# Quantised convolutions, a two-way state-space scan and a top-two expert mixture

A Trainium2 kernel in Tile, and a series of changes to it. Each change is traced through the code, then its result is given.

Two quantised 3×3 convolutions run first: VectorE, ScalarE and GpSimd build padded bf16 inputs, TensorE accumulates the taps in PSUM, and the results go through DRAM as `o1_d` and `y_d`. The second half treats the images in pairs and cuts the work into generators `part_a` to `part_e2`: layer norms, projections and a short convolution, decay exponents, masked decay products, gated outputs, routing and experts. `weave` advances these generators at the times listed in `T`, so that one round mixes the stages of several pairs. Tile pools with a few slots per tag hold the intermediates, the PSUM tags share eight banks, and Tile orders the reads and writes that conflict. `behind` adds issue edges on ScalarE that keep the silu and the exponential table functions apart.

## The kernel

This version passes the check below.

~~~python
from contextlib import ExitStack
import concourse.bass as bass
import concourse.tile as tile
from concourse import mybir
from concourse.masks import make_identity
from concourse._compat import with_exitstack
F32 = mybir.dt.float32
BF16 = mybir.dt.bfloat16
AF = mybir.ActivationFunctionType
ALU = mybir.AluOpType
AX = mybir.AxisListType
P = 128
NT = 256
EPS = 1e-5
MAGIC = 12582912.0
NLEV = 15.0
NH = 4
HD = 64
DI = NH * HD
DC = DI + 2 * 64
NE = 8
BIG = 1e38
LNMIN = 2.0 ** -60
G = 4
@with_exitstack
def kernel_body(ctx: ExitStack, tc: tile.TileContext, a: dict):
    from concourse import bass_isa
    nc = tc.nc
    x_d, out_d = a["x"], a["out"]
    B = x_d.shape[0]
    NP = B // 2
    NG = B // G
    PSUM = bass.MemoryType.PSUM
    x_c = x_d.rearrange("b c s -> c b s")
    out_c = out_d.rearrange("b c s -> c b s")
    const = ctx.enter_context(tc.tile_pool(name="const", bufs=1))
    wts = ctx.enter_context(tc.tile_pool(name="wts", bufs=1))
    dram = ctx.enter_context(tc.tile_pool(name="dram", bufs=1, space=bass.MemoryType.DRAM))
    o1_d = [dram.tile([P, 2, NT], F32, name=f"o1_{i}", tag=f"o1_{i}") for i in range(NP)]
    y_d = [dram.tile([P, 2, NT], F32, name=f"y_{i}", tag=f"y_{i}") for i in range(NP)]
    g_d = [dram.tile([NE, 4 * P], F32, name=f"gd_{i}", tag=f"gd_{i}") for i in range(4)]
    parts_d = [
        dram.tile([2 * G, 3, NH, 2, 3, P], BF16, name=f"parts_{i}", tag=f"parts_{i}") for i in range(2)
    ]
    ident = const.tile([P, P], F32, name="ident")
    make_identity(nc, ident)
    identb = const.tile([P, P], BF16, name="identb")
    nc.vector.tensor_copy(identb, ident)
    ones = const.tile([P, P], F32, name="ones")
    nc.gpsimd.memset(ones, 1.0)
    def mask(t, chan, step, base):
        nc.gpsimd.affine_select(
            out=t, in_=ones, pattern=[[step, P]], compare_op=ALU.is_ge, fill=0.0,
            base=base, channel_multiplier=chan,
        )
    sums = [const.tile([P, 2, P], F32, name=f"sums{d}") for d in range(2)]
    mask(sums[0][:, 0, :], -1, 1, 0)
    mask(sums[0][:, 1, :], 1, -1, -1)
    mask(sums[1][:, 0, :], 1, -1, 0)
    mask(sums[1][:, 1, :], -1, 1, -1)
    for d in range(2):
        nc.vector.tensor_scalar(sums[d][:, 1, :], sums[d][:, 1, :], -1.0, None, ALU.mult)
    blocks = [[(0, 0), (0, 1), (1, 1)], [(1, 0), (1, 1), (0, 0)]]
    mhalf = const.tile([P, 8], F32, name="mhalf")
    nc.gpsimd.memset(mhalf, -0.5)
    euler = const.tile([P, 4], F32, name="euler")
    nc.gpsimd.memset(euler, 2.718281828459045)
    desc = const.tile([P, NE], F32, name="desc")
    for e in range(NE):
        nc.gpsimd.memset(desc[:, e : e + 1], float(NE - e))
    heads = const.tile([P, NH], F32, name="heads")
    triple = const.tile([P, G], F32, name="triple")
    nc.gpsimd.memset(heads, 0.0)
    nc.gpsimd.memset(triple, 0.0)
    for m in range(G):
        for q in range(3):
            for t in (3 + 4 * q, 15 + 4 * q):
                nc.gpsimd.affine_select(
                    out=heads, in_=heads, pattern=[[-1, NH]], compare_op=ALU.not_equal,
                    fill=-1.0, base=-(32 * m + t), channel_multiplier=1,
                )
            nc.gpsimd.affine_select(
                out=triple[:, m : m + 1], in_=triple[:, m : m + 1], pattern=[[0, 1]], compare_op=ALU.not_equal,
                fill=1.0, base=-(32 * m + q), channel_multiplier=1,
            )
    def vec(name, ap):
        t = const.tile([P, 1], F32, name=name)
        nc.sync.dma_start(t, ap.unsqueeze(1))
        return t
    def row(name, ap):
        t = const.tile([P, ap.shape[0]], F32, name=name)
        nc.sync.dma_start(t, ap.partition_broadcast(P))
        return t
    gam1, bet1 = vec("gam1", a["L0_conv_gamma1"]), vec("bet1", a["L0_conv_beta1"])
    gam2, bet2 = vec("gam2", a["L0_conv_gamma2"]), vec("bet2", a["L0_conv_beta2"])
    def rsqrt_eps(out, var, eps):
        nc.vector.tensor_scalar(out, var, eps, None, ALU.add)
        n = out.shape[1]
        half = mhalf[:, :n] if n <= 8 else mhalf[:, 0:1].to_broadcast([P, n])
        nc.gpsimd.tensor_tensor(out, out, half, ALU.pow)
    CROSS, DIAGONAL = [1, 3, 4, 5, 7], [0, 2, 4, 6, 8]
    def conv_weights(parts, how, setup, w_d, pat, taps, tag):
        w = setup.tile([P, 9, P], F32, name=f"w_{tag}", tag="w")
        nc.sync.dma_start(w, w_d)
        t = setup.tile([P, 9, P], F32, name=f"t_{tag}", tag="t")
        nc.scalar.activation(t, w, AF.Tanh)
        mx = setup.tile([P, 1], F32, name=f"mx_{tag}", tag="mx")
        nc.vector.tensor_reduce(mx, t, AX.XY, ALU.max, apply_absolute_value=True)
        am = setup.tile([P, 1], F32, name=f"am_{tag}", tag="am")
        nc.gpsimd.partition_all_reduce(am, mx, P, bass_isa.ReduceOp.max)
        yield
        nc.vector.tensor_scalar(am, am, 2.0, None, ALU.mult)
        rm = setup.tile([P, 1], F32, name=f"rm_{tag}", tag="rm")
        nc.vector.reciprocal(rm, am)
        nc.vector.tensor_scalar(t, t, rm, 0.5, ALU.mult, ALU.add)
        nc.vector.tensor_scalar(t, t, NLEV, MAGIC, ALU.mult, ALU.add)
        nc.vector.tensor_scalar(t, t, MAGIC, 2.0, ALU.subtract, ALU.mult)
        nc.vector.scalar_tensor_tensor(
            w, t, -NLEV, pat.unsqueeze(2).to_broadcast([P, 9, P]), ALU.add, ALU.mult
        )
        nc.scalar.copy(parts[:, :, 0, :], w)
        yield
        nc.vector.tensor_tensor(t, w, parts[:, :, 0, :], ALU.subtract)
        nc.vector.tensor_reduce(mx, t, AX.XY, ALU.max, apply_absolute_value=True)
        nc.gpsimd.partition_all_reduce(am, mx, P, bass_isa.ReduceOp.max)
        nc.vector.tensor_scalar(am, am, 0.0, 2.0, ALU.not_equal, ALU.mult)
        for tap in range(9):
            if tap not in taps:
                nc.vector.scalar_tensor_tensor(am, pat[:, tap : tap + 1], 0.0, am, ALU.not_equal, ALU.max)
        nc.vector.tensor_copy(how, am)
        nc.scalar.copy(parts[:, :, 1, :], t)
        nc.gpsimd.tensor_tensor(w, t, parts[:, :, 1, :], ALU.subtract)
        nc.scalar.copy(parts[:, :, 2, :], w)
    def quantise(q, hp):
        nc.vector.tensor_scalar(q, q, 0.0, NLEV, ALU.max, ALU.min)
        nc.vector.tensor_scalar(
            hp[:, :, 1:17, 1:17], q.rearrange("p b (h w) -> p b h w", w=16), MAGIC, MAGIC, ALU.add, ALU.subtract
        )
    def conv3x3(ps, hp, wq, taps, nq):
        passes = [(tap, q) for tap in taps for q in range(nq)]
        for n, (tap, q) in enumerate(passes):
            dy, dx = tap // 3, tap % 3
            nc.tensor.matmul(
                ps, wq[:, tap, q, :], hp[:, :, dy : dy + 16, dx : dx + 16],
                start=(n == 0), stop=(n == len(passes) - 1),
            )
    def by_weights(how, phase, taps):
        some = nc.values_load(how[0:1, 0:1], min_val=0, max_val=2)
        with tc.If(some > 0) as cmp:
            with tc.If(some > 1) as cmp2:
                phase(range(9), 3)
            with cmp2.Else():
                phase(range(9), 1)
        with cmp.Else():
            phase(taps, 1)
    wz = wts.tile([P, 2, DI], F32, name="wz")
    wdt = wts.tile([P, P], F32, name="wdt")
    wx = [wts.tile([P, DC], F32, name=f"wx{d}") for d in range(2)]
    cw = wts.tile([P, 2, 3, 4], F32, name="cw")
    cb = wts.tile([P, 2, 3], F32, name="cb")
    dcol = wts.tile([P, 2, 2], F32, name="dcol")
    wo = [wts.tile([P, 2, P], F32, name=f"wo{d}") for d in range(2)]
    aneg = wts.tile([P, 2, G, NH, 2], F32, name="aneg")
    dtb = wts.tile([P, 2, G, NH, 2], F32, name="dtb")
    rw = wts.tile([P, P], F32, name="rw")
    ew = wts.tile([P, NE, P], F32, name="ew")
    ares = const.tile([P, B], F32, name="ares")
    bres = const.tile([P, B], F32, name="bres")
    how1 = const.tile([P, 1], mybir.dt.int32, name="how1")
    how2 = const.tile([P, 1], mybir.dt.int32, name="how2")
    pat1, pat2 = row("pat1", a["L0_conv_pat1"]), row("pat2", a["L0_conv_pat2"])
    rb = row("rb", a["L1_ffn_router_b"])
    sc2 = const.tile([P, 1], F32, name="sc2")
    bi2 = const.tile([P, 1], F32, name="bi2")
    def padded(pool):
        ts = []
        for k in range(4):
            t = pool.tile([P, 2, 18, 18], BF16, name=f"hpad{k}", bufs=1)
            nc.gpsimd.memset(t, 0.0)
            ts.append(t)
        return ts
    w2s = ExitStack()
    w2p = w2s.enter_context(tc.tile_pool(name="w2p", bufs=1, side="right"))
    wq2 = w2p.tile([P, 9, 3, P], BF16, name="wq2")
    ress = ExitStack()
    res = ress.enter_context(tc.tile_pool(name="res", bufs=1))
    with tc.tile_pool(name="w1p", bufs=1) as w1p:
        grp = w1p.tile([P, P], F32, name="grp")
        nc.gpsimd.affine_select(
            out=grp, in_=ones, pattern=[[-4, 32], [0, 4]], compare_op=ALU.is_ge, fill=0.0,
            base=0, channel_multiplier=1,
        )
        nc.gpsimd.affine_select(
            out=grp, in_=grp, pattern=[[4, 32], [0, 4]], compare_op=ALU.is_ge, fill=0.0,
            base=3, channel_multiplier=-1,
        )
        nc.vector.tensor_scalar(grp, grp, 0.25, None, ALU.mult)
        onec = w1p.tile([P, P], F32, name="onec")
        nc.gpsimd.memset(onec, 1.0 / P)
        sc1 = w1p.tile([P, B], F32, name="sc1")
        bi1 = w1p.tile([P, B], F32, name="bi1")
        wq1 = w1p.tile([P, 9, 3, P], BF16, name="wq1")
        o1st = w1p.tile([P, NP, 6], F32, name="o1st")
        with tc.tile_pool(name="setup1", bufs=1) as setup, tc.tile_pool(
            name="psa", bufs=1, space=PSUM
        ) as psa:
            weights = conv_weights(wq1, how1, setup, a["L0_conv_w1"], pat1, CROSS, "c1")
            next(weights)
            xr = []
            for i in range(NP):
                t = res.tile([P, 2, NT], F32, name=f"xr{i}", tag=f"xr{i}")
                nc.sync.dma_start(t, x_c[:, 2 * i : 2 * i + 2, :])
                xr.append(t)
            bst = setup.tile([P, B, 6], F32, name="bst")
            def tb(name):
                return setup.tile([P, B], F32, name=name)
            mean, var, dm, gm, dev, qv, ga = (tb(n) for n in ("mean", "var", "dm", "gm", "dev", "qv", "ga"))
            for c in range(4):
                of = slice(c * B // 4, (c + 1) * B // 4)
                for b in range(B)[of]:
                    nc.vector.bn_stats(bst[:, b, :], xr[b // 2][:, b % 2, :])
                mean_, var_, dm_, gm_, dev_, qv_, ga_ = (t[:, of] for t in (mean, var, dm, gm, dev, qv, ga))
                nc.vector.tensor_tensor(mean_, bst[:, of, 1], bst[:, of, 4], ALU.add)
                nc.vector.tensor_scalar(mean_, mean_, 0.5, None, ALU.mult)
                nc.vector.tensor_tensor(dm_, bst[:, of, 1], bst[:, of, 4], ALU.subtract)
                nc.vector.tensor_tensor(dm_, dm_, dm_, ALU.mult)
                nc.vector.tensor_tensor(var_, bst[:, of, 2], bst[:, of, 5], ALU.add)
                nc.vector.tensor_scalar(dm_, dm_, 0.25, None, ALU.mult)
                nc.vector.scalar_tensor_tensor(var_, var_, 1.0 / NT, dm_, ALU.mult, ALU.add)
                gm_ps = psa.tile([P, B // 4], F32, name=f"gm_ps{c}", tag="gm_ps", bufs=2)
                nc.tensor.matmul(gm_ps, grp, mean_, start=True, stop=True)
                nc.vector.tensor_copy(gm_, gm_ps)
                nc.vector.tensor_tensor(dev_, mean_, gm_, ALU.subtract)
                nc.vector.tensor_tensor(qv_, dev_, dev_, ALU.mult)
                nc.vector.tensor_tensor(qv_, qv_, var_, ALU.add)
                gv_ps = psa.tile([P, B // 4], F32, name=f"gv_ps{c}", tag="gv_ps", bufs=2)
                nc.tensor.matmul(gv_ps, grp, qv_, start=True, stop=True)
                rsqrt_eps(ga_, gv_ps, EPS)
                nc.vector.scalar_tensor_tensor(bres[:, of], gm_, -1.0, ga_, ALU.mult, ALU.mult)
                nc.vector.tensor_scalar(ares[:, of], ga_, 1.0, None, ALU.add)
                nc.vector.tensor_tensor(dev_, dev_, ga_, ALU.mult)
                nc.vector.tensor_tensor(var_, var_, ga_, ALU.mult)
                nc.vector.tensor_tensor(var_, var_, ga_, ALU.mult)
                if c != 1:
                    next(weights, None)
            bm = setup.tile([P, 1], F32, name="bm")
            nc.vector.tensor_reduce(bm, dev, AX.X, ALU.add)
            nc.vector.tensor_scalar(bm, bm, 1.0 / B, None, ALU.mult)
            nc.vector.tensor_scalar(dev, dev, bm, None, ALU.subtract)
            nc.vector.tensor_tensor(dev, dev, dev, ALU.mult)
            nc.vector.tensor_tensor(var, var, dev, ALU.add)
            bv = setup.tile([P, 1], F32, name="bv")
            nc.vector.tensor_reduce(bv, var, AX.X, ALU.add)
            nc.vector.tensor_scalar(bv, bv, 1.0 / B, None, ALU.mult)
            rs = setup.tile([P, 1], F32, name="rs")
            rsqrt_eps(rs, bv, EPS)
            nc.vector.tensor_scalar(rs, rs, gam1, NLEV, ALU.mult, ALU.mult)
            b15 = setup.tile([P, 1], F32, name="b15")
            nc.vector.tensor_scalar(b15, bet1, NLEV, None, ALU.mult)
            nc.vector.tensor_scalar(sc1, ga, rs, None, ALU.mult)
            nc.vector.tensor_scalar(bi1, bres, bm, rs, ALU.subtract, ALU.mult)
            nc.vector.tensor_scalar(bi1, bi1, b15, None, ALU.add)
        def second_weights(setup, psw):
            def centre(w, n):
                ps = psw.tile([P, 512], F32, name="cm", tag="cm")
                nc.tensor.matmul(ps[:, :n], onec, w, start=True, stop=True)
                nc.vector.tensor_tensor(w, w, ps[:, :n], ALU.subtract)
            def spread(w, bias, n):
                nc.vector.scalar_tensor_tensor(w, bias, 1.0 / P, w, ALU.mult, ALU.add)
            nc.gpsimd.memset(rw, 0.0)
            nc.gpsimd.memset(wdt, 0.0)
            nc.sync.dma_start(rw[:, :NE], a["L1_ffn_router_w"])
            nc.sync.dma_start(ew, a["L1_ffn_expert_w"].rearrange("e d c -> d e c"))
            eb = setup.tile([P, NE, P], F32, name="eb")
            nc.sync.dma_start(eb, a["L1_ffn_expert_b"].partition_broadcast(P))
            centre(rw[:, :NE], NE)
            spread(rw[:, :NE], rb, NE)
            for k in range(2):
                part = ew[:, 4 * k : 4 * k + 4, :].rearrange("p e c -> p (e c)")
                centre(part, 512)
                spread(part, eb[:, 4 * k : 4 * k + 4, :].rearrange("p e c -> p (e c)"), 512)
            yield
            for d, pre in enumerate(("L1_attn_fwd_", "L1_attn_bwd_")):
                ip = a[pre + "in_proj"]
                nc.sync.dma_start(wz[:, d, :], ip[:, 0:DI])
                halves = [(DI, 0), (DI + 64, 64)] if d == 0 else [(DI + 64, 0), (DI, 64)]
                with nc.allow_non_contiguous_dma(reason="a few columns"):
                    nc.sync.dma_start(wdt[:, d * NH : (d + 1) * NH], ip[:, DI + DC : DI + DC + NH])
                    nc.sync.dma_start(wx[d][:, 0:DI], ip[:, DI : 2 * DI])
                    nc.sync.dma_start(
                        cw[:, d, 0:2, :], a[pre + "conv_w"][0:DI, :].rearrange("(n p) k -> p n k", p=P)
                    )
                    nc.sync.dma_start(cb[:, d, 0:2], a[pre + "conv_b"][0:DI].rearrange("(n p) -> p n", p=P))
                    for c, at in halves:
                        nc.sync.dma_start(wx[d][:, DI + at : DI + at + 64], ip[:, DI + c : DI + c + 64])
                        nc.sync.dma_start(cw[at : at + 64, d, 2, :], a[pre + "conv_w"][c : c + 64, :])
                        nc.sync.dma_start(cb[at : at + 64, d, 2:3], a[pre + "conv_b"][c : c + 64].unsqueeze(1))
                for into, of in ((dtb, "dt_bias"), (aneg, "A_log")):
                    few = setup.tile([P, NH], F32, name=f"few_{of}{d}", tag=f"few_{of}")
                    nc.sync.dma_start(few, a[pre + of].partition_broadcast(P))
                    for m in range(G):
                        nc.vector.tensor_copy(into[:, d, m], few.unsqueeze(2).to_broadcast([P, NH, 2]))
                for h in range(NH):
                    nc.sync.dma_start(
                        dcol[64 * (h % 2) : 64 * (h % 2) + 64, d, h // 2 : h // 2 + 1],
                        a[pre + "D"][h : h + 1].partition_broadcast(64),
                    )
                nw = setup.tile([P, 2], F32, name=f"nw{d}", tag="nw")
                with nc.allow_non_contiguous_dma(reason="256 words"):
                    nc.sync.dma_start(nw, a[pre + "norm_w"].rearrange("(k p) -> p k", p=P))
                nc.sync.dma_start(wo[d], a[pre + "out_proj"].rearrange("(k p) c -> p k c", p=P))
                for k in range(2):
                    nc.vector.tensor_scalar(wo[d][:, k, :], wo[d][:, k, :], nw[:, k : k + 1], None, ALU.mult)
            nc.scalar.activation(aneg, aneg, AF.Exp)
            nc.vector.tensor_scalar(aneg, aneg, -1.0, None, ALU.mult)
            yield
            yield from conv_weights(wq2, how2, setup, a["L0_conv_w2"], pat2, DIAGONAL, "c2")
        def conv1(taps, nq):
            with tc.tile_pool(name="pb", bufs=3) as pb, tc.tile_pool(
                name="psb", bufs=4, space=PSUM
            ) as psb, tc.tile_pool(name="setup2", bufs=1) as setup, tc.tile_pool(
                name="psw", bufs=2, space=PSUM
            ) as psw:
                hpads = padded(pb)
                weights = second_weights(setup, psw)
                def quantised(i):
                    q = pb.tile([P, 2, NT], F32, name=f"q1_{i}", tag="q")
                    b = 2 * i
                    nc.scalar.activation(
                        q[:, 0, :], xr[i][:, 0, :], AF.Identity, bias=bi1[:, b : b + 1], scale=sc1[:, b : b + 1]
                    )
                    nc.gpsimd.tensor_scalar(
                        q[:, 1, :], xr[i][:, 1, :], sc1[:, b + 1 : b + 2], bi1[:, b + 1 : b + 2], ALU.mult, ALU.add
                    )
                    quantise(q, hpads[i % 4])
                quantised(0)
                quantised(1)
                for i in range(NP):
                    if i + 2 < NP:
                        quantised(i + 2)
                    ps = psb.tile([P, 2, NT], F32, name=f"cv1_{i}", tag="cv")
                    conv3x3(ps, hpads[i % 4], wq1, taps, nq)
                    o1 = pb.tile([P, 2, NT], F32, name=f"o1_{i}", tag="o1")
                    nc.scalar.copy(o1, ps)
                    nc.vector.bn_stats(o1st[:, i, :], o1.rearrange("p b s -> p (b s)"))
                    nc.sync.dma_start(o1_d[i], o1)
                    if i % max(NP // 8, 1) == 1:
                        next(weights, None)
                for _ in weights:
                    pass
        by_weights(how1, conv1, CROSS)
        with tc.tile_pool(name="pd", bufs=1) as pb:
            mv2 = pb.tile([P, 2], F32, name="mv2")
            nc.vector.bn_aggr(mv2, o1st)
            rs2 = pb.tile([P, 1], F32, name="rs2")
            nc.vector.tensor_scalar(rs2, mv2[:, 1:2], 1.0 / (NLEV * NLEV) ** 2, None, ALU.mult)
            rsqrt_eps(rs2, rs2, EPS)
            nc.vector.tensor_scalar(sc2, rs2, gam2, 1.0 / NLEV, ALU.mult, ALU.mult)
            tmp2 = pb.tile([P, 1], F32, name="tmp2")
            nc.vector.tensor_tensor(tmp2, mv2[:, 0:1], sc2, ALU.mult)
            nc.vector.scalar_tensor_tensor(bi2, bet2, NLEV, tmp2, ALU.mult, ALU.subtract)
    def conv2(taps, nq):
        with tc.tile_pool(name="pc", bufs=5) as pc, tc.tile_pool(name="psc", bufs=4, space=PSUM) as psc:
            hpads = padded(pc)
            def quantised(i):
                q = pc.tile([P, 2, NT], F32, name=f"q2_{i}", tag="q")
                nc.sync.dma_start(q, o1_d[i])
                nc.scalar.activation(q, q, AF.Identity, bias=bi2, scale=sc2)
                quantise(q, hpads[i % 4])
            quantised(0)
            quantised(1)
            for i in range(NP):
                b = 2 * i
                if i + 2 < NP:
                    quantised(i + 2)
                ps = psc.tile([P, 2, NT], F32, name=f"cv2_{i}", tag="cv")
                conv3x3(ps, hpads[i % 4], wq2, taps, nq)
                for kk in range(2):
                    nc.gpsimd.tensor_scalar(
                        xr[i][:, kk, :], xr[i][:, kk, :], ares[:, b + kk : b + kk + 1], bres[:, b + kk : b + kk + 1],
                        ALU.mult, ALU.add,
                    )
                nc.vector.scalar_tensor_tensor(xr[i], ps, 1.0 / (NLEV * NLEV), xr[i], ALU.mult, ALU.add)
                nc.sync.dma_start(y_d[i], xr[i])
    by_weights(how2, conv2, DIAGONAL)
    ress.close()
    w2s.close()
    late = ctx.enter_context(tc.tile_pool(name="late", bufs=1))
    never = [late.tile([P, P], BF16, name=f"never{d}") for d in range(2)]
    for d in range(2):
        nc.vector.tensor_scalar(never[d], sums[d][:, 0, :], 1.0, 1e30, ALU.subtract, ALU.mult)
    rows, cols = [], []
    for k in range(2):
        r = late.tile([P, 2, NH, 2, P], BF16, name=f"rows{k}")
        c = late.tile([P, G, 2, 2, 2, P], BF16, name=f"cols{k}")
        rows.append(r)
        cols.append(c)
    for k in range(2):
        for d in range(2):
            nc.gpsimd.tensor_copy(rows[k][:, d], heads.unsqueeze(2).to_broadcast([P, NH, 2 * P]))
        nc.vector.tensor_copy(cols[k], triple.unsqueeze(2).to_broadcast([P, G, 8 * P]))
    cczs = [[late.tile([P, 2 * NT], F32, name=f"cc{k}_{d}") for d in range(2)] for k in range(2)]
    gts = [late.tile([P, P], F32, name=f"gt{k}") for k in range(2)]
    daz = late.tile([P, 2, P], F32, name="daz")
    lwz = late.tile([P, P], F32, name="lwz")
    for t in (*cczs[0], *cczs[1], *gts, daz, lwz):
        nc.gpsimd.memset(t, 0.0)
    pr = ctx.enter_context(tc.tile_pool(name="pr", bufs=2))
    sm = ctx.enter_context(tc.tile_pool(name="sm", bufs=2))
    ps_ = ctx.enter_context(tc.tile_pool(name="ps", bufs=1, space=PSUM))
    BANKS = {"x": 2, "s": 2, "y": 1, "f": 1, "o": 2}
    def bank(name, tag):
        return ps_.tile([P, 512], F32, name=name, tag=tag, bufs=BANKS[tag])
    def bank4(name, tag):
        return bank(name, tag).rearrange("p (t l) -> p t l", l=P)
    def behind(which, issue):
        with ExitStack() as held:
            for ins in last[which]:
                held.enter_context(tc.issue_after(ins.ins))
            return issue()
    NTL = 2 * G
    NR = NTL * NH
    def layernorm(src, dst, nm):
        s6 = sm.tile([P, 4, 6], F32, name=f"s6{nm}", tag="s6")
        mv = sm.tile([P, 4, 2], F32, name=f"mv{nm}", tag="mv")
        rstd = sm.tile([P, 4], F32, name=f"rstd{nm}", tag="rstd")
        for t in range(4):
            nc.vector.bn_stats(s6[:, t, :], src[:, t, :])
        for t in range(4):
            nc.vector.bn_aggr(mv[:, t, :], s6[:, t, :])
        rsqrt_eps(rstd, mv[:, :, 1], EPS)
        nmr = sm.tile([P, 4], F32, name=f"nmr{nm}", tag="nmr")
        nc.vector.scalar_tensor_tensor(nmr, mv[:, :, 0], -1.0, rstd, ALU.mult, ALU.mult)
        yield
        for t in range(4):
            nc.scalar.activation(
                dst[:, t, :], src[:, t, :], AF.Identity, bias=nmr[:, t : t + 1], scale=rstd[:, t : t + 1]
            )
        yield
    last = {"silu": [], "exp": []}
    yts, uTs = {}, {}
    def part_a(i):
        y = pr.tile([P, 4, P], F32, name=f"y{i}", tag="y")
        nc.sync.dma_start(y, y_d[i].rearrange("p b (j l) -> p (b j) l", l=P))
        yield
        yt_ps = bank4(f"yt_ps{i}", "o")
        for t in range(4):
            nc.tensor.transpose(yt_ps[:, t, :], y[:, t, :], ident)
        yt = yts[i] = pr.tile([P, 4, P], F32, name=f"yt{i}", tag="yt", bufs=5)
        nc.scalar.copy(yt, yt_ps)
        yield
        u = pr.tile([P, 4, P], F32, name=f"u{i}", tag="u", bufs=2)
        yield from layernorm(yt, u, f"a{i}")
        u_ps = bank4(f"u_ps{i}", "o")
        for t in range(4):
            nc.tensor.transpose(u_ps[:, t, :], u[:, t, :], ident)
        uT = uTs[i] = pr.tile([P, 4 * P], F32, name=f"uT{i}", tag="uT", bufs=4)
        nc.scalar.copy(uT, u_ps.rearrange("p t l -> p (t l)"))
        yield
    def part_c(g):
        def small(nm):
            return sm.tile([P, 2, NR], F32, name=f"{nm}{g}", tag=nm, bufs=1)
        dtr, ex, w1, lw, eq, dt = (small(n) for n in ("dtr", "ex", "w1", "lw", "eq", "dt"))
        by = dtr.rearrange("p d (m h j) -> p d m h j", m=G, h=NH)
        for k in range(2):
            dt_ps = bank(f"dt_ps{g}_{k}", "o").rearrange("p (b j c) -> p b j c", b=2, j=2)
            for b in range(2):
                for j in range(2):
                    t = 2 * b + j
                    nc.tensor.matmul(
                        dt_ps[:, b, j, :], uTs[2 * g + k][:, t * P : (t + 1) * P], wdt, start=True, stop=True
                    )
            for d in range(2):
                nc.vector.tensor_tensor(
                    by[:, d, 2 * k : 2 * k + 2], dt_ps[:, :, :, d * NH : (d + 1) * NH].rearrange("p b j h -> p b h j"),
                    dtb[:, d, 2 * k : 2 * k + 2], ALU.add,
                )
        nc.vector.scalar_tensor_tensor(ex, dtr, -1.0, dtr, ALU.mult, ALU.min)
        yield
        behind("silu", lambda: nc.scalar.activation(ex, ex, AF.Exp))
        nc.vector.tensor_scalar(w1, ex, 1.0, None, ALU.add)
        nc.scalar.activation(lw, w1, AF.Ln)
        yield
        nc.vector.tensor_scalar(w1, w1, 1.0, None, ALU.subtract)
        nc.vector.tensor_scalar(eq, w1, 0.0, None, ALU.is_equal)
        nc.vector.tensor_tensor(w1, w1, eq, ALU.add)
        nc.vector.tensor_tensor(lw, lw, eq, ALU.add)
        nc.vector.reciprocal(w1, w1)
        nc.vector.tensor_tensor(lw, lw, w1, ALU.mult)
        nc.vector.tensor_tensor(lw, lw, ex, ALU.mult)
        nc.vector.scalar_tensor_tensor(dt, dtr, 0.0, lw, ALU.max, ALU.add)
        nc.vector.tensor_scalar(lw, dt, LNMIN, None, ALU.max)
        yield
        now = nc.scalar.activation(lw, lw, AF.Ln)
        last["exp"].append(now)
        nc.vector.tensor_scalar(lwz[:, : 2 * NR], lw.rearrange("p d r -> p (d r)"), -1.0, None, ALU.mult)
        for d in range(2):
            nc.vector.tensor_tensor(
                daz[:, d, d * NR : (d + 1) * NR], dt[:, d], aneg[:, d].rearrange("p m h j -> p (m h j)"), ALU.mult
            )
        yield
        r_ps = bank(f"r_ps{g}", "o")
        for d in range(2):
            nc.tensor.matmul(
                r_ps[:, : 2 * P], daz[:, d], sums[d].rearrange("p q l -> p (q l)"), start=(d == 0), stop=False
            )
        nc.tensor.matmul(r_ps[:, P : 2 * P], lwz, ident, start=False, stop=True)
        nc.tensor.matmul(r_ps[:, 2 * P : 3 * P], lwz, ident, start=True, stop=True)
        left = sm.tile([2 * NR, 3 * P], F32, name=f"left{g}", tag="left", bufs=1)
        pd, rest = parts_d[g % 2], r_ps[: 2 * NR, : 3 * P]
        for q in range(3):
            part = sm.tile([2 * NR, 3 * P], BF16, name=f"part{g}_{q}", tag="part")
            nc.vector.tensor_copy(part, rest)
            if q < 2:
                nc.vector.tensor_tensor(left, rest, part, ALU.subtract)
                rest = left
            nc.sync.dma_start(pd[:, q].rearrange("n h j e l -> n (h j) (e l)"), part)
        yield
        rt, ct = rows[g % 2], cols[g % 2]
        for m in range(G):
            for d in range(2):
                of, at = pd[d * G + m], 32 * m
                nc.sync.dma_start(
                    rt[at : at + 3, d].rearrange("q h j l -> q (h j) l"),
                    of[:, :, :, 0, :].rearrange("q h j l -> q (h j) l"),
                )
                nc.sync.dma_start(
                    ct[at + 3 : at + 15, m, d].rearrange("r j e l -> r j (e l)"),
                    of[:, :, :, 0:2, :].rearrange("q h j e l -> (q h) j (e l)"),
                )
                nc.sync.dma_start(
                    ct[at + 15 : at + 27, m, d, :, 0, :], of[:, :, :, 2, :].rearrange("q h j l -> (q h) j l")
                )
        yield
    xcs, xts, bcs, ccs, zs = {}, {}, {}, {}, {}
    def part_b1(i):
        xc = xcs[i] = [pr.tile([P, 2, 2 * NT], F32, name=f"xc{i}_{d}", tag="xc", bufs=4) for d in range(2)]
        bc = bcs[i] = pr.tile([P, 2, 2 * NT], F32, name=f"bc{i}", tag="bc")
        for d, n in ((0, 2), (1, 2), (0, 0), (0, 1), (1, 0), (1, 1)):
            ps = bank(f"x_ps{i}_{d}_{n}", "x")
            nc.tensor.matmul(ps, wx[d][:, n * P : (n + 1) * P], uTs[i], start=True, stop=True)
            acc = (bc[:, d, :] if n == 2 else xc[d][:, n, :]).rearrange("p (b l) -> p b l", l=NT)
            raw = ps.rearrange("p (b l) -> p b l", l=NT)
            nc.scalar.activation(acc, raw, AF.Identity, bias=cb[:, d, n : n + 1], scale=cw[:, d, n, 3:4])
            for back in range(1, 4):
                to, of = slice(back, NT), slice(0, NT - back)
                if d == 1:
                    to, of = of, to
                nc.vector.scalar_tensor_tensor(
                    acc[:, :, to], raw[:, :, of], cw[:, d, n, 3 - back : 4 - back], acc[:, :, to],
                    ALU.mult, ALU.add,
                )
            yield
    def part_b2(i):
        xc, bc, uT = xcs[i], bcs[i], uTs.pop(i)
        cc = ccs[i] = cczs[i % 2]
        z = zs[i] = [pr.tile([P, 2, 2 * NT], F32, name=f"z{i}_{d}", tag="z", bufs=3) for d in range(2)]
        xt = xts[i] = [pr.tile([P, 4, 2 * P], F32, name=f"xt{i}_{d}", tag="xt", bufs=3) for d in range(2)]
        def silu(out, in_):
            return behind("exp", lambda: nc.scalar.activation(out, in_, AF.Silu))
        silu(bc, bc)
        nc.sync.dma_start(cc[0][0:64, :], bc[64:128, 0, :])
        nc.sync.dma_start(cc[1][64:128, :], bc[0:64, 1, :])
        yield
        for d in range(2):
            now = silu(xc[d], xc[d])
            yield
            for n in range(2):
                ps = bank(f"z_ps{i}_{d}_{n}", "x")
                nc.tensor.matmul(ps, wz[:, d, n * P : (n + 1) * P], uT, start=True, stop=True)
                now = silu(z[d][:, n, :], ps)
                yield
                ps = bank4(f"xt_ps{i}_{d}_{n}", "o")
                for c in range(4):
                    t = 2 * n + c // 2
                    nc.tensor.transpose(ps[:, c, :], xc[d][:, c % 2, t * P : (t + 1) * P], ident)
                nc.scalar.copy(xt[d][:, 2 * n : 2 * n + 2, :].rearrange("p t c -> p (t c)"), ps.rearrange("p c l -> p (c l)"))
                yield
        last["silu"] = [now]
    ess = {}
    def part_d1(i):
        bc, cc = bcs.pop(i), ccs.pop(i)
        g = i // 2
        r_, c_ = rows[g % 2], cols[g % 2]
        for d in range(2):
            s0, s1 = d, 1 - d
            for k in range(2):
                m = 2 * (i % 2) + k
                tok = lambda s: slice(k * NT + s * P, k * NT + (s + 1) * P)
                g_ps = bank(f"g_ps{i}_{d}_{k}", "o")
                nc.tensor.matmul(
                    g_ps[:, 0:NT], bc[:, d, tok(s0)], cc[d][:, k * NT : (k + 1) * NT], start=True, stop=True
                )
                nc.tensor.matmul(
                    g_ps[:, NT : NT + P], bc[:, d, tok(s1)], cc[d][:, tok(s1)], start=True, stop=True
                )
                e0 = pr.tile([P, NH, 2, P], F32, name=f"e0{i}_{d}_{k}", tag="e0", bufs=4)
                e1 = pr.tile([P, NH, P], F32, name=f"e1{i}_{d}_{k}", tag="e1", bufs=4)
                for s, t in ((s0, s0), (s0, s1), (s1, s1)):
                    sg = bank(f"sg{i}_{d}_{k}_{s}{t}", "s").rearrange("p (h l) -> p h l", l=P)
                    if s == t:
                        nc.tensor.matmul(
                            sg, identb, never[d].unsqueeze(1).to_broadcast([P, NH, P]), start=True, stop=False
                        )
                    nc.tensor.matmul(
                        sg, c_[:, m, d, s, 0 if s == t else 1, :], r_[:, d, :, t, :], start=(s != t), stop=True
                    )
                    into = e0[:, :, t, :] if s == s0 else e1
                    now = behind("silu", lambda: nc.scalar.activation(into, sg, AF.Exp))
                    if (d, k, s) == (1, 1, s1):
                        last["exp"].append(now)
                    yield
                nc.vector.tensor_tensor(
                    e0.rearrange("p h t l -> p h (t l)"), e0.rearrange("p h t l -> p h (t l)"),
                    g_ps[:, 0:NT].unsqueeze(1).to_broadcast([P, NH, NT]), ALU.mult,
                )
                nc.vector.tensor_tensor(
                    e1, e1, g_ps[:, NT : NT + P].unsqueeze(1).to_broadcast([P, NH, P]), ALU.mult
                )
                ess[i, d, k] = e0, e1
                yield
    ygs, sqs = {}, {}
    def part_d2(i, d):
        xc, xt, z = xcs[i][d], xts[i][d], zs[i][d]
        s0, s1 = d, 1 - d
        es = [ess.pop((i, d, k)) for k in range(2)]
        ygs[i, d], sq2, ys = [], [], []
        for n in range(2):
            y_ps = bank(f"y_ps{i}_{d}_{n}", "y").rearrange("p (b l) -> p b l", l=NT)
            ys.append(y_ps)
            for k in range(2):
                e0, e1 = es[k]
                for q in range(2):
                    h = 2 * n + q
                    nc.tensor.matmul(
                        y_ps[64 * q : 64 * q + 64, k, :], xt[:, 2 * k + s0, 64 * h : 64 * h + 64],
                        e0[:, h].rearrange("p t l -> p (t l)"), start=True, stop=False,
                    )
                for q in range(2):
                    h = 2 * n + q
                    nc.tensor.matmul(
                        y_ps[64 * q : 64 * q + 64, k, s1 * P : (s1 + 1) * P], xt[:, 2 * k + s1, 64 * h : 64 * h + 64],
                        e1[:, h, :], start=False, stop=True,
                    )
        for n in range(2):
            yg = pr.tile([P, 2 * NT], F32, name=f"yg{i}_{d}_{n}", tag="yg", bufs=5)
            nc.vector.scalar_tensor_tensor(
                yg, xc[:, n, :], dcol[:, d, n : n + 1], ys[n].rearrange("p b l -> p (b l)"), ALU.mult, ALU.add
            )
            nc.gpsimd.tensor_tensor(yg, yg, z[:, n, :], ALU.mult)
            sq = pr.tile([P, 2 * NT], F32, name=f"sq{i}_{d}_{n}", tag="sq", bufs=4)
            nc.scalar.activation(sq, yg, AF.Square)
            ygs[i, d].append(yg)
            sq2.append(sq)
            if n == 1:
                nc.gpsimd.tensor_tensor(sq2[0], sq2[0], sq2[1], ALU.add)
                sqs[i, d] = sq2[0]
            yield
    t2s, gates = {}, {}
    def part_d3(i):
        rr = sm.tile([P, 2, 4], F32, name=f"rr{i}", tag="rr")
        for d in range(2):
            n_ps = bank4(f"n_ps{i}_{d}", "o")
            sq = sqs.pop((i, d))
            for t in range(4):
                nc.tensor.matmul(n_ps[:, t, :], sq[:, t * P : (t + 1) * P], ones, start=True, stop=True)
            nc.vector.tensor_scalar(rr[:, d, :], n_ps[:, :, 0], 1.0 / DI, None, ALU.mult)
        rr = rr.rearrange("p d t -> p (d t)")
        rsqrt_eps(rr, rr, EPS)
        yield
        t2 = t2s[i] = pr.tile([P, 4, P], F32, name=f"t2{i}", tag="t2", bufs=3)
        yt, yg = yts.pop(i), [ygs.pop((i, d)) for d in range(2)]
        for k in range(2):
            o_ps = bank(f"o_ps{i}_{k}", "o")
            for j in range(2):
                t = 2 * k + j
                for d in range(2):
                    for n in range(2):
                        nc.tensor.matmul(
                            o_ps[:, (2 * j + d) * P : (2 * j + d + 1) * P], yg[d][n][:, t * P : (t + 1) * P],
                            wo[d][:, n, :], start=(n == 0), stop=(n == 1),
                        )
            for j in range(2):
                t = 2 * k + j
                for d in range(2):
                    nc.vector.scalar_tensor_tensor(
                        t2[:, t, :], o_ps[:, (2 * j + d) * P : (2 * j + d + 1) * P],
                        rr[:, 4 * d + t : 4 * d + t + 1], yt[:, t, :] if d == 0 else t2[:, t, :], ALU.mult, ALU.add,
                    )
            yield
    def part_e1(i):
        t2 = t2s[i]
        u2 = pr.tile([P, 4, P], F32, name=f"u2{i}", tag="u", bufs=2)
        yield from layernorm(t2, u2, f"b{i}")
        u2_ps = bank4(f"u2_ps{i}", "o")
        for t in range(4):
            nc.tensor.transpose(u2_ps[:, t, :], u2[:, t, :], ident)
        u2T = pr.tile([P, 4 * P], F32, name=f"u2T{i}", tag="u2T", bufs=3)
        nc.scalar.activation(u2T, u2_ps.rearrange("p t l -> p (t l)"), AF.Identity, bias=1.0)
        yield
        r_ps = bank(f"rt_ps{i}", "o")
        for t in range(4):
            nc.tensor.matmul(
                r_ps[:, t * P : (t + 1) * P], u2T[:, t * P : (t + 1) * P], rw, start=True, stop=True
            )
        def small8(nm):
            return sm.tile([P, 4, NE], F32, name=f"{nm}{i}", tag=nm)
        def small1(nm):
            return sm.tile([P, 4], F32, name=f"{nm}{i}", tag=nm)
        def bc_e(ap):
            return ap.unsqueeze(2).to_broadcast([P, 4, NE])
        lg = small8("lg")
        gt = gts[i % 2][:, : 4 * NE].rearrange("p (t e) -> p t e", e=NE)
        nc.vector.tensor_copy(lg, r_ps.rearrange("p (t c) -> p t c", c=P)[:, :, :NE])
        yield
        tops, sels = [], []
        for c in range(2):
            mx, sel, fi = small1(f"mx{c}"), small8(f"sel{c}"), small1(f"fi{c}")
            nc.vector.tensor_reduce(mx, lg, AX.X, ALU.max)
            nc.vector.tensor_tensor(sel, lg, bc_e(mx), ALU.is_equal)
            nc.vector.tensor_tensor(sel, sel, desc.unsqueeze(1).to_broadcast([P, 4, NE]), ALU.mult)
            nc.vector.tensor_reduce(fi, sel, AX.X, ALU.max)
            nc.vector.tensor_tensor(sel, sel, bc_e(fi), ALU.is_equal)
            if c == 0:
                nc.vector.scalar_tensor_tensor(lg, sel, -BIG, lg, ALU.mult, ALU.add)
            tops.append(mx)
            sels.append(sel)
            yield
        e2, g1 = small1("e2"), small1("g1")
        nc.vector.tensor_tensor(e2, tops[1], tops[0], ALU.subtract)
        nc.gpsimd.tensor_tensor(e2, euler, e2, ALU.pow)
        yield
        nc.vector.tensor_scalar(g1, e2, 1.0, None, ALU.add)
        nc.vector.reciprocal(g1, g1)
        nc.vector.tensor_tensor(e2, e2, g1, ALU.mult)
        nc.vector.tensor_tensor(gt, sels[0], bc_e(g1), ALU.mult)
        nc.vector.tensor_tensor(sels[1], sels[1], bc_e(e2), ALU.mult)
        nc.vector.tensor_tensor(gt, gt, sels[1], ALU.add)
        yield
        gt_ps = bank(f"gt_ps{i}", "o")
        nc.tensor.transpose(gt_ps[:, :P], gts[i % 2], ident)
        gT = pr.tile([4 * NE, P], F32, name=f"gT{i}", tag="gT")
        nc.scalar.copy(gT, gt_ps[: 4 * NE, :P])
        nc.sync.dma_start(g_d[i % 4].rearrange("e (t l) -> t e l", l=P), gT)
        gates[i] = u2T
        yield
    def part_e2(i):
        t2, u2T = t2s.pop(i), gates.pop(i)
        f_ps = bank(f"f_ps{i}", "f")
        for t in range(4):
            nc.tensor.matmul(
                f_ps[:, t * P : (t + 1) * P], t2[:, t, :], ident, start=(t == 0), stop=False, is_transpose=True
            )
        for e in range(NE):
            if e % 2 == 0:
                gb = pr.tile([P, 2, 4 * P], F32, name=f"gb{i}_{e}", tag="gb", bufs=3)
                nc.sync.dma_start(gb, g_d[i % 4][e : e + 2, :].partition_broadcast(P))
            nc.gpsimd.tensor_tensor(gb[:, e % 2], gb[:, e % 2], u2T, ALU.mult)
            nc.tensor.matmul(f_ps, ew[:, e, :], gb[:, e % 2], start=False, stop=(e == NE - 1))
            yield
        ob = pr.tile([P, 2, NT], F32, name=f"ob{i}", tag="ob")
        nc.scalar.copy(ob.rearrange("p b s -> p (b s)"), f_ps)
        nc.sync.dma_start(out_c[:, 2 * i : 2 * i + 2, :], ob)
        yield
    def weave(*streams):
        steps = [(t, at, gen) for at, (gen, times) in enumerate(streams) for t in times]
        for _, _, gen in sorted(steps, key=lambda s: s[:2]):
            next(gen, None)
        for gen, _ in streams:
            assert next(gen, None) is None
    def even(n, a, b):
        return [a + (b - a) * (k + 0.5) / n for k in range(n)]
    def exponentials():
        last["silu"] = [
            behind("silu", lambda: nc.scalar.preload_act_table_set("natural_log_exp_and_others"))
        ]
        last["exp"] = []
    def has(i):
        return 0 <= i < NP
    T = {
        "d1": even(16, 0.000, 0.504),
        "d20": even(2, 0.501, 0.743),
        "d21": even(2, 0.633, 0.961),
        "b1": even(6, 0.020, 0.492),
        "b2": even(11, 0.542, 0.793),
        "d3": [0.038, 0.174, 0.214],
        "e1": [0.303, 0.376, 0.467, 0.506, 0.658, 0.673, 0.717, 0.840, 0.850],
        "e2": even(9, 0.280, 0.950),
        "a": even(5, 0.132, 0.819),
        "c": even(7, 0.150, 0.501),
    }
    for i in range(-4, NP + 2):
        exponentials()
        s = []
        if has(i):
            s += [(part_d1(i), T["d1"]), (part_d2(i, 0), T["d20"]), (part_d2(i, 1), T["d21"])]
        if has(i + 1):
            s += [(part_b1(i + 1), T["b1"]), (part_b2(i + 1), T["b2"])]
        if has(i - 1):
            s += [(part_d3(i - 1), T["d3"]), (part_e1(i - 1), T["e1"])]
        if has(i - 2):
            s += [(part_e2(i - 2), T["e2"])]
        if has(i + 4):
            s += [(part_a(i + 4), T["a"])]
        if i % 2 == 0 and has(i + 2):
            s += [(part_c(i // 2 + 1), T["c"])]
        weave(*s)
def kernel(**inputs):
    import numpy as np
    import concourse.bacc as bacc
    from concourse.bass_utils import run_bass_kernel_spmd as run
    x = np.asarray(inputs["x"])
    B, C, H, W = x.shape
    host = {}
    for name, v in inputs.items():
        v = np.asarray(v)
        if name == "x":
            v = v.reshape(B, C, H * W)
        elif name.endswith(("conv_w1", "conv_w2")):
            v = v.transpose(1, 2, 3, 0).reshape(C, 9, C)
        elif name.endswith(("pat1", "pat2")):
            v = v.reshape(9)
        host[name] = np.ascontiguousarray(v)
    nc = bacc.Bacc("TRN2", target_bir_lowering=False, num_devices=1)
    arrays, args = {}, {}
    for name, v in host.items():
        arrays[f"in_{name}"] = v
        args[name] = nc.dram_tensor(f"in_{name}", v.shape, mybir.dt.from_np(v.dtype), kind="ExternalInput").ap()
    args["out"] = nc.dram_tensor("out", (B, C, H * W), F32, kind="ExternalOutput").ap()
    with tile.TileContext(nc) as tc:
        kernel_body(tc, args)
    r = run(nc, [arrays], core_ids=[0])
    return r.results[0]["out"].reshape(B, C, H, W)
~~~

## The check

Each version is built for the chip and then run in the instruction-level simulator with its race detector on. The run must end, and the outputs must be finite and agree with the reference within bounds. A version can fail by a data race (a PSUM bank conflict among them), a semaphore race, a deadlock, NaN or inf, wrong values, a read of memory that it has not written, or a refusal by the build. The simulator fills memory that was never written with NaN and refuses most reads of bytes that still belong to an earlier tile. Tile gives a tile its slot at its first write; tiles of one tag take their slots in the order in which the code first writes them, while other ready work may be reordered; a deadlock over slots is found when the kernel is built.

## Change 1, to the kernel above

~~~diff
--- before.py
+++ after.py
@@ -685,7 +685,7 @@
                 for d in range(2):
                     nc.vector.scalar_tensor_tensor(
                         t2[:, t, :], o_ps[:, (2 * j + d) * P : (2 * j + d + 1) * P],
-                        rr[:, 4 * d + t : 4 * d + t + 1], yt[:, t, :] if d == 0 else t2[:, t, :], ALU.mult, ALU.add,
+                        rr[:, 2 * t + d : 2 * t + d + 1], yt[:, t, :] if d == 0 else t2[:, t, :], ALU.mult, ALU.add,
                     )
             yield
     def part_e1(i):
@@ -701,7 +701,7 @@
         r_ps = bank(f"rt_ps{i}", "o")
         for t in range(4):
             nc.tensor.matmul(
-                r_ps[:, t * P : (t + 1) * P], u2T[:, t * P : (t + 1) * P], rw, start=True, stop=True
+                r_ps[:, NE * t : NE * t + NE], u2T[:, t * P : (t + 1) * P], rw, start=True, stop=True
             )
         def small8(nm):
             return sm.tile([P, 4, NE], F32, name=f"{nm}{i}", tag=nm)
@@ -711,7 +711,7 @@
             return ap.unsqueeze(2).to_broadcast([P, 4, NE])
         lg = small8("lg")
         gt = gts[i % 2][:, : 4 * NE].rearrange("p (t e) -> p t e", e=NE)
-        nc.vector.tensor_copy(lg, r_ps.rearrange("p (t c) -> p t c", c=P)[:, :, :NE])
+        nc.vector.tensor_copy(lg.rearrange("p t e -> p (t e)"), r_ps[:, : NE * 4])
         yield
         tops, sels = [], []
         for c in range(2):
~~~

The change reads the rr scalars in part_d3 at column 2 * t + d, and packs the router logits in part_e1 into NE adjacent columns of r_ps per token tile. Two things are to be checked: whether column 2 * t + d of rr holds the value for direction d and tile t, and whether each router matmul's moving operand rw is as wide as its slice of r_ps.

`rr` is created as `[P, 2, 4]` and flattened by `rr.rearrange("p d t -> p (d t)")`, so the norm of direction d and tile t stands at column 4 * d + t. Column 2 * t + d is the same column only for (0, 0) and (1, 3). For d = 1, t = 0 the update reads column 1, which holds d = 0, t = 1, while its own norm stands at column 4. Six of the eight scalars are wrong, but every slice is one column wide and legal, so this fault concerns values alone.

`rw` is `wts.tile([P, P], F32, name="rw")`: 128 columns, cleared as a whole, with the router weights in the first 8. The matmul still passes all of `rw` as its moving operand. A product lhsT.T @ rhs has one output column per moving column, hence 128, while `r_ps[:, NE * t : NE * t + NE]` offers 8.

The first router matmul, at t = 0, therefore cannot be formed. The build stops there, before any run could show the misread norms.

Verdict: the build refuses it.

Result: the version was refused by the build.

~~~text
AssertionError: matmul output free dimension mismatch: expected 128 (rhs free dimension), but got 8
  line 831, in kernel: kernel_body(tc, args)
  line 807, in kernel_body: weave(*s)
  line 768, in weave: next(gen, None)
  line 703, in part_e1: nc.tensor.matmul(
~~~

## Change 2, to the kernel above

~~~diff
--- before.py
+++ after.py
@@ -20,6 +20,7 @@
 DC = DI + 2 * 64
 NE = 8
 BIG = 1e38
+FMAX = 3.4028234e38
 LNMIN = 2.0 ** -60
 G = 4
 @with_exitstack
@@ -44,8 +45,6 @@
     ]
     ident = const.tile([P, P], F32, name="ident")
     make_identity(nc, ident)
-    identb = const.tile([P, P], BF16, name="identb")
-    nc.vector.tensor_copy(identb, ident)
     ones = const.tile([P, P], F32, name="ones")
     nc.gpsimd.memset(ones, 1.0)
     def mask(t, chan, step, base):
@@ -386,9 +385,6 @@
     ress.close()
     w2s.close()
     late = ctx.enter_context(tc.tile_pool(name="late", bufs=1))
-    never = [late.tile([P, P], BF16, name=f"never{d}") for d in range(2)]
-    for d in range(2):
-        nc.vector.tensor_scalar(never[d], sums[d][:, 0, :], 1.0, 1e30, ALU.subtract, ALU.mult)
     rows, cols = [], []
     for k in range(2):
         r = late.tile([P, 2, NH, 2, P], BF16, name=f"rows{k}")
@@ -594,28 +590,26 @@
                 nc.tensor.matmul(
                     g_ps[:, NT : NT + P], bc[:, d, tok(s1)], cc[d][:, tok(s1)], start=True, stop=True
                 )
+                for at in (s0 * P, NT):
+                    nc.vector.tensor_tensor(g_ps[:, at : at + P], g_ps[:, at : at + P], sums[d][:, 0, :], ALU.mult)
                 e0 = pr.tile([P, NH, 2, P], F32, name=f"e0{i}_{d}_{k}", tag="e0", bufs=4)
                 e1 = pr.tile([P, NH, P], F32, name=f"e1{i}_{d}_{k}", tag="e1", bufs=4)
                 for s, t in ((s0, s0), (s0, s1), (s1, s1)):
                     sg = bank(f"sg{i}_{d}_{k}_{s}{t}", "s").rearrange("p (h l) -> p h l", l=P)
-                    if s == t:
-                        nc.tensor.matmul(
-                            sg, identb, never[d].unsqueeze(1).to_broadcast([P, NH, P]), start=True, stop=False
-                        )
                     nc.tensor.matmul(
-                        sg, c_[:, m, d, s, 0 if s == t else 1, :], r_[:, d, :, t, :], start=(s != t), stop=True
+                        sg, c_[:, m, d, s, 0 if s == t else 1, :], r_[:, d, :, t, :], start=True, stop=True
                     )
                     into = e0[:, :, t, :] if s == s0 else e1
                     now = behind("silu", lambda: nc.scalar.activation(into, sg, AF.Exp))
                     if (d, k, s) == (1, 1, s1):
                         last["exp"].append(now)
                     yield
-                nc.vector.tensor_tensor(
-                    e0.rearrange("p h t l -> p h (t l)"), e0.rearrange("p h t l -> p h (t l)"),
-                    g_ps[:, 0:NT].unsqueeze(1).to_broadcast([P, NH, NT]), ALU.mult,
-                )
-                nc.vector.tensor_tensor(
-                    e1, e1, g_ps[:, NT : NT + P].unsqueeze(1).to_broadcast([P, NH, P]), ALU.mult
+                nc.vector.scalar_tensor_tensor(
+                    e0.rearrange("p h t l -> p h (t l)"), e0.rearrange("p h t l -> p h (t l)"), FMAX,
+                    g_ps[:, 0:NT].unsqueeze(1).to_broadcast([P, NH, NT]), ALU.min, ALU.mult,
+                )
+                nc.vector.scalar_tensor_tensor(
+                    e1, e1, FMAX, g_ps[:, NT : NT + P].unsqueeze(1).to_broadcast([P, NH, P]), ALU.min, ALU.mult
                 )
                 ess[i, d, k] = e0, e1
                 yield
~~~

The change drops the never matmuls and instead multiplies the diagonal blocks of g_ps by sums[d][:, 0, :], clamping the exponentials to FMAX before the product. Two things are to be checked: whether the blocks of g_ps at s0 * P and NT are zeroed exactly where never[d] masked sg, and whether the FMAX clamp leaves every masked entry of e0 and e1 finite before its multiplication by zero.

`sums[d][:, 0, :]` holds 1 on the allowed triangle and 0 elsewhere, and the dropped `never[d]` was that mask minus 1, times 1e30, so both mark the same entries. In `g_ps` keys lie on partitions. Columns 0 to `NT` belong to key block s0, so `s0 * P` starts its diagonal block, and `NT` starts the block (s1, s1). Both are multiplied before either product reads them, so the zeros fall where the mask was.

The clamp is on VectorE, but `nc.scalar.activation(into, sg, AF.Exp)` comes first and stores its result in `e0`. For d = 0 and a query t before key s, `sg` holds the sum of dt * exp(A_log) over tokens t + 1 to s, plus log dt. That sum is positive, spans up to 127 tokens and is bounded by no line. An average of 0.8 per token carries it past 101, and where `sg` passes 88.7 an fp32 exponential is inf.

With such decays already the first diagonal block, i = 0, d = 0, k = 0, s = t = 0, is written with inf. By arithmetic the clamp and the zero would still give 0; what is broken is the check's rule against inf.

Verdict: it produces NaN or inf.

Result: the version produced NaN or inf.

~~~text
NonfiniteError: dt.float32@sg0_0_0_00_10745_set:[[512, 128], [1, 512]]_acted has 24573 nonfinite elements, 37.49542236328125%
~~~

## Change 3, to the kernel above

~~~diff
--- before.py
+++ after.py
@@ -747,17 +747,15 @@
     def part_e2(i):
         t2, u2T = t2s.pop(i), gates.pop(i)
         f_ps = bank(f"f_ps{i}", "f")
-        for t in range(4):
-            nc.tensor.matmul(
-                f_ps[:, t * P : (t + 1) * P], t2[:, t, :], ident, start=(t == 0), stop=False, is_transpose=True
-            )
         for e in range(NE):
             if e % 2 == 0:
                 gb = pr.tile([P, 2, 4 * P], F32, name=f"gb{i}_{e}", tag="gb", bufs=3)
                 nc.sync.dma_start(gb, g_d[i % 4][e : e + 2, :].partition_broadcast(P))
             nc.gpsimd.tensor_tensor(gb[:, e % 2], gb[:, e % 2], u2T, ALU.mult)
-            nc.tensor.matmul(f_ps, ew[:, e, :], gb[:, e % 2], start=False, stop=(e == NE - 1))
+            nc.tensor.matmul(f_ps, ew[:, e, :], gb[:, e % 2], start=(e == 0), stop=False)
             yield
+        for t in range(4):
+            nc.tensor.matmul(f_ps[:, t * P : (t + 1) * P], t2[:, t, :], ident, start=False, stop=(t == 3))
         ob = pr.tile([P, 2, NT], F32, name=f"ob{i}", tag="ob")
         nc.scalar.copy(ob.rearrange("p b s -> p (b s)"), f_ps)
         nc.sync.dma_start(out_c[:, 2 * i : 2 * i + 2, :], ob)
@@ -778,16 +776,16 @@
     def has(i):
         return 0 <= i < NP
     T = {
-        "d1": even(16, 0.000, 0.504),
-        "d20": even(2, 0.501, 0.743),
-        "d21": even(2, 0.633, 0.961),
-        "b1": even(6, 0.020, 0.492),
-        "b2": even(11, 0.542, 0.793),
-        "d3": [0.038, 0.174, 0.214],
-        "e1": [0.303, 0.376, 0.467, 0.506, 0.658, 0.673, 0.717, 0.840, 0.850],
-        "e2": even(9, 0.280, 0.950),
-        "a": even(5, 0.132, 0.819),
-        "c": even(7, 0.150, 0.501),
+        "d1": even(16, 0.0, 0.45),
+        "d20": even(2, 0.45, 0.7),
+        "d21": even(2, 0.7, 0.98),
+        "b1": even(6, 0.0, 0.5),
+        "b2": even(11, 0.5, 1.0),
+        "d3": [0.12, 0.18, 0.26],
+        "e1": [0.32, 0.38, 0.44, 0.5, 0.56, 0.6, 0.64, 0.7, 0.78],
+        "e2": even(9, 0.0, 0.85),
+        "a": even(5, 0.1, 0.9),
+        "c": even(7, 0.0, 0.5),
     }
     for i in range(-4, NP + 2):
         exponentials()
~~~

The change moves the t2 terms in part_e2 behind the expert matmuls, as plain accumulating matmuls against ident, and retimes the steps in T. Two things are to be checked: whether the e == 0 matmul opens f_ps over every column to which the t2 matmuls later add, and whether the new times keep every producer ahead of its consumers and every tag within its bufs.

`f_ps` is 512 fp32 columns, one bank. The e == 0 matmul has `start=True` and a 512-column `gb[:, e % 2]`, so it writes every column on all 128 partitions. The Trainium skill's page "PSUM — Partial Sum Buffer" states that a later matmul without that flag adds where a column was written. The four t2 matmuls cover columns 0 to 511 in steps of 128, and t2.T @ ident is the transpose. The copy to `ob` follows them.

In round i, `part_e2(i - 2)` reads t2 until 0.80 while `part_d3(i - 1)` fills the next: two of three slots. `part_d3` reads the oldest `yt` at 0.26, and `part_a` writes a new one at 0.34, so five slots suffice.

`part_d1` ends at 0.436, before `part_d2` begins at 0.5125. Its four `e0` and `e1` slots are read until 0.77, and the next round refills them. Of the `o` tiles only `g_ps` spans a yield, so the second slot serves the others. `part_d2` reads the first `z` until 0.6375; `part_b2` needs that slot at 0.84. `uT` has four slots for pairs i + 1 to i + 4. The new `gates` entry is set at 0.78, a round before its use.

Verdict: it passes the check.

Result: the version passed the check.

## Change 4, to the kernel above

~~~diff
--- before.py
+++ after.py
@@ -40,7 +40,7 @@
     y_d = [dram.tile([P, 2, NT], F32, name=f"y_{i}", tag=f"y_{i}") for i in range(NP)]
     g_d = [dram.tile([NE, 4 * P], F32, name=f"gd_{i}", tag=f"gd_{i}") for i in range(4)]
     parts_d = [
-        dram.tile([2 * G, 3, NH, 2, 3, P], BF16, name=f"parts_{i}", tag=f"parts_{i}") for i in range(2)
+        dram.tile([2 * G, 3, NH, 2, 4, P], BF16, name=f"parts_{i}", tag=f"parts_{i}") for i in range(2)
     ]
     ident = const.tile([P, P], F32, name="ident")
     make_identity(nc, ident)
@@ -53,13 +53,13 @@
             out=t, in_=ones, pattern=[[step, P]], compare_op=ALU.is_ge, fill=0.0,
             base=base, channel_multiplier=chan,
         )
-    sums = [const.tile([P, 2, P], F32, name=f"sums{d}") for d in range(2)]
+    sums = [const.tile([P, 3, P], F32, name=f"sums{d}") for d in range(2)]
     mask(sums[0][:, 0, :], -1, 1, 0)
-    mask(sums[0][:, 1, :], 1, -1, -1)
+    mask(sums[0][:, 2, :], 1, -1, -1)
     mask(sums[1][:, 0, :], 1, -1, 0)
-    mask(sums[1][:, 1, :], -1, 1, -1)
+    mask(sums[1][:, 2, :], -1, 1, -1)
     for d in range(2):
-        nc.vector.tensor_scalar(sums[d][:, 1, :], sums[d][:, 1, :], -1.0, None, ALU.mult)
+        nc.vector.tensor_scalar(sums[d][:, 1, :], sums[d][:, 0, :], -1.0, None, ALU.mult)
     blocks = [[(0, 0), (0, 1), (1, 1)], [(1, 0), (1, 1), (0, 0)]]
     mhalf = const.tile([P, 8], F32, name="mhalf")
     nc.gpsimd.memset(mhalf, -0.5)
~~~

The change widens parts_d to four blocks and sums to three, with block 1 the negated block 0 and the strict triangle, unnegated, in block 2. Two things are to be checked: whether the flattened sums[d] matches the columns of r_ps that the daz matmul writes, and whether part covers the same blocks as pd[:, q], each with the meaning its readers into rows and cols expect.

`sums` is now `const.tile([P, 3, P], ...)`, and `part_c` passes `sums[d].rearrange("p q l -> p (q l)")`, which is 3 * 128 = 384 columns. The destination in that matmul is still `r_ps[:, : 2 * P]`, 256 columns. The output needs one column per moving column, so the operands disagree by a whole block. The first call, d = 0 in `part_c(0)`, cannot be formed, and the build stops there.

`part` is `[2 * NR, 3 * P]`, 64 rows of 384. `pd[:, q]` now flattens to 8 by 8 rows of 4 * 128 = 512, so the store would also lack a block. That DMA stands after the matmul in the same step, so it is not reached.

The meanings moved as well. The off-diagonal readers take block 1 into `cols` and expect the negated strict sum minus log dt. Block 1 of `sums` is now the negated inclusive triangle, and no reader was changed to the new order. These faults lie behind the matmul, which is the first thing to break.

Verdict: the build refuses it.

Result: the version was refused by the build.

~~~text
AssertionError: matmul output free dimension mismatch: expected 384 (rhs free dimension), but got 256
  line 831, in kernel: kernel_body(tc, args)
  line 807, in kernel_body: weave(*s)
  line 768, in weave: next(gen, None)
  line 504, in part_c: nc.tensor.matmul(
~~~

## Change 5, to the kernel above

~~~diff
--- before.py
+++ after.py
@@ -642,10 +642,9 @@
                         y_ps[64 * q : 64 * q + 64, k, s1 * P : (s1 + 1) * P], xt[:, 2 * k + s1, 64 * h : 64 * h + 64],
                         e1[:, h, :], start=False, stop=True,
                     )
-        for n in range(2):
             yg = pr.tile([P, 2 * NT], F32, name=f"yg{i}_{d}_{n}", tag="yg", bufs=5)
             nc.vector.scalar_tensor_tensor(
-                yg, xc[:, n, :], dcol[:, d, n : n + 1], ys[n].rearrange("p b l -> p (b l)"), ALU.mult, ALU.add
+                yg, xc[:, n, :], dcol[:, d, n : n + 1], y_ps.rearrange("p b l -> p (b l)"), ALU.mult, ALU.add
             )
             nc.gpsimd.tensor_tensor(yg, yg, z[:, n, :], ALU.mult)
             sq = pr.tile([P, 2 * NT], F32, name=f"sq{i}_{d}_{n}", tag="sq", bufs=4)
@@ -658,14 +657,16 @@
             yield
     t2s, gates = {}, {}
     def part_d3(i):
-        rr = sm.tile([P, 2, 4], F32, name=f"rr{i}", tag="rr")
+        n_ps = bank(f"n_ps{i}", "o")
         for d in range(2):
-            n_ps = bank4(f"n_ps{i}_{d}", "o")
             sq = sqs.pop((i, d))
             for t in range(4):
-                nc.tensor.matmul(n_ps[:, t, :], sq[:, t * P : (t + 1) * P], ones, start=True, stop=True)
-            nc.vector.tensor_scalar(rr[:, d, :], n_ps[:, :, 0], 1.0 / DI, None, ALU.mult)
-        rr = rr.rearrange("p d t -> p (d t)")
+                c = 2 * t + d
+                nc.tensor.matmul(
+                    n_ps[:, 64 * c : 64 * c + 64], sq[:, t * P : (t + 1) * P], ones[:, 0:64], start=True, stop=True
+                )
+        rr = sm.tile([P, 8], F32, name=f"rr{i}", tag="rr")
+        nc.vector.tensor_scalar(rr, n_ps.rearrange("p (c q) -> p c q", q=64)[:, :, 0], 1.0 / DI, None, ALU.mult)
         rsqrt_eps(rr, rr, EPS)
         yield
         t2 = t2s[i] = pr.tile([P, 4, P], F32, name=f"t2{i}", tag="t2", bufs=3)
~~~

The change joins the two loops of part_d2, so each y_ps is consumed before the next is written, and gathers all eight norms of part_d3 into one n_ps bank and rr tile. Two things are to be checked: whether the single y slot and the ess tiles stay valid across the moved yield, and whether the column of rr written for (d, t) is the one the t2 update reads.

The tag "y" has one slot. In each n the matmuls fill `y_ps`, and the `scalar_tensor_tensor` into `yg` reads it before the next `y_ps` is written. The d = 0 steps fall at 0.56 and 0.68 and the d = 1 steps at 0.715 and 0.88, so the four tiles take the slot in turn. `es` holds the popped `ess` tiles across the yield, and their four slots per tag are refilled only by `part_d1` of the next round. `xt` of d = 0 is read until 0.68, before its slot is wanted at 0.736. This place holds.

In `part_d3` the norm for (d, t) is written at `c = 2 * t + d`, and `rr` copies the eight groups in that order. The t2 update still reads `rr[:, 4 * d + t : 4 * d + t + 1]`. For d = 0, t = 1 that is column 1, which holds d = 1, t = 0; for d = 1, t = 0 it is column 4, which holds d = 0, t = 2.

Only (0, 0) and (1, 3) agree. Six of eight terms of t2 are scaled by another norm, and t2 goes into `f_ps` and the output.

Verdict: it gives wrong values.

Result: the version gave wrong values.

~~~text
output 0 (128, 128, 16, 16): relative error 5.749e-01 (under 2e-2 is asked for); farthest at (15, 23, 8, 13): -204.2883758544922 for -3.9825329780578613
~~~

## Change 6, to the kernel above

~~~diff
--- before.py
+++ after.py
@@ -20,6 +20,7 @@
 DC = DI + 2 * 64
 NE = 8
 BIG = 1e38
+FMAX = 3.4028234e38
 LNMIN = 2.0 ** -60
 G = 4
 @with_exitstack
@@ -44,8 +45,6 @@
     ]
     ident = const.tile([P, P], F32, name="ident")
     make_identity(nc, ident)
-    identb = const.tile([P, P], BF16, name="identb")
-    nc.vector.tensor_copy(identb, ident)
     ones = const.tile([P, P], F32, name="ones")
     nc.gpsimd.memset(ones, 1.0)
     def mask(t, chan, step, base):
@@ -386,9 +385,6 @@
     ress.close()
     w2s.close()
     late = ctx.enter_context(tc.tile_pool(name="late", bufs=1))
-    never = [late.tile([P, P], BF16, name=f"never{d}") for d in range(2)]
-    for d in range(2):
-        nc.vector.tensor_scalar(never[d], sums[d][:, 0, :], 1.0, 1e30, ALU.subtract, ALU.mult)
     rows, cols = [], []
     for k in range(2):
         r = late.tile([P, 2, NH, 2, P], BF16, name=f"rows{k}")
@@ -585,7 +581,6 @@
         for d in range(2):
             s0, s1 = d, 1 - d
             for k in range(2):
-                m = 2 * (i % 2) + k
                 tok = lambda s: slice(k * NT + s * P, k * NT + (s + 1) * P)
                 g_ps = bank(f"g_ps{i}_{d}_{k}", "o")
                 nc.tensor.matmul(
@@ -599,23 +594,24 @@
                 for s, t in ((s0, s0), (s0, s1), (s1, s1)):
                     sg = bank(f"sg{i}_{d}_{k}_{s}{t}", "s").rearrange("p (h l) -> p h l", l=P)
                     if s == t:
-                        nc.tensor.matmul(
-                            sg, identb, never[d].unsqueeze(1).to_broadcast([P, NH, P]), start=True, stop=False
-                        )
-                    nc.tensor.matmul(
-                        sg, c_[:, m, d, s, 0 if s == t else 1, :], r_[:, d, :, t, :], start=(s != t), stop=True
-                    )
+                        for half in range(2):
+                            of = slice(half * HD, half * HD + HD)
+                            nc.tensor.matmul(
+                                sg[:, :, of], c_[:, k, d, 2 * s + half, :], r_[:, d, :, t, of], start=True, stop=True
+                            )
+                    else:
+                        nc.tensor.matmul(sg, c_[:, k, d, 4, :], r_[:, d, :, t, :], start=True, stop=True)
                     into = e0[:, :, t, :] if s == s0 else e1
                     now = behind("silu", lambda: nc.scalar.activation(into, sg, AF.Exp))
                     if (d, k, s) == (1, 1, s1):
                         last["exp"].append(now)
                     yield
-                nc.vector.tensor_tensor(
-                    e0.rearrange("p h t l -> p h (t l)"), e0.rearrange("p h t l -> p h (t l)"),
-                    g_ps[:, 0:NT].unsqueeze(1).to_broadcast([P, NH, NT]), ALU.mult,
-                )
-                nc.vector.tensor_tensor(
-                    e1, e1, g_ps[:, NT : NT + P].unsqueeze(1).to_broadcast([P, NH, P]), ALU.mult
+                nc.vector.scalar_tensor_tensor(
+                    e0.rearrange("p h t l -> p h (t l)"), e0.rearrange("p h t l -> p h (t l)"), FMAX,
+                    g_ps[:, 0:NT].unsqueeze(1).to_broadcast([P, NH, NT]), ALU.min, ALU.mult,
+                )
+                nc.vector.scalar_tensor_tensor(
+                    e1, e1, FMAX, g_ps[:, NT : NT + P].unsqueeze(1).to_broadcast([P, NH, P]), ALU.min, ALU.mult
                 )
                 ess[i, d, k] = e0, e1
                 yield
~~~

The change removes identb and never, computes the diagonal sg blocks in two halves with new indices into cols, and clamps exponentials to FMAX before multiplying by g_ps. Two things are to be checked: whether c_[:, k, d, 2 * s + half, :] and c_[:, k, d, 4, :] name blocks that cols holds for pair i, and whether entries of e0 and e1 outside the triangle still become zero.

`cols` tiles have the shape `[P, G, 2, 2, 2, P]`: partition, m, d, token block, e, column. The index `c_[:, k, d, 2 * s + half, :]` names five of six axes. Its fourth index selects the token block and its fifth keeps both e, so the stationary operand is [P, 2, P] with 256 free elements. A matmul gives one output partition per stationary column, but `sg[:, :, of]` has 128 partitions. The first such call is i = 0, d = 0, k = 0, s = t = 0, half = 0, and the build stops at it.

Further calls are wrong too: index 2 * s + half reaches 3 and the other branch uses 4, on an axis of 2. With `m` gone, an odd i would read the entries of the even pair. None of these is reached.

With `never` removed, nothing adds -1e30 outside the triangle, and no line multiplies `g_ps` by `sums[d][:, 0, :]`. Taking the minimum with `FMAX` only bounds an entry, so those of `e0` and `e1` outside the triangle would stay nonzero. That is a fault in values, and the refused matmul comes before any run.

Verdict: the build refuses it.

Result: the version was refused by the build.

~~~text
AssertionError: matmul output partition dimension mismatch: expected 256 (lhsT free dimension), but got 128
  line 827, in kernel: kernel_body(tc, args)
  line 803, in kernel_body: weave(*s)
  line 764, in weave: next(gen, None)
  line 599, in part_d1: nc.tensor.matmul(
~~~
